# A change to a kernel

A Trainium2 kernel in raw Bass. Each change is traced through the code before it is run; then its result is given, and at the end why.

## The inputs

From the reference program:

~~~python
kernel_name = 'mk_gnn_preln_d2_gnn_r32_af7b15'
~~~

The reference program's inputs, by name, type and shape:

~~~text
x: float32 [3125, 256]
src: int32 [53125]
dst: int32 [53125]
edge_type_2: int32 [53125]
edge_weight: float32 [53125]
L0_gnn_w1: float32 [256, 256]
L0_gnn_gamma1: float32 [256]
L0_gnn_beta1: float32 [256]
L0_gnn_w2: float32 [256, 256]
L0_gnn_eps_weight: float32 [1]
L0_gnn_gamma_h: float32 [256]
L0_gnn_beta_h: float32 [256]
L1_gnn_W_rel: float32 [2, 256, 256]
L1_gnn_b_rel: float32 [2, 256]
L1_gnn_W_ih: float32 [1024, 256]
L1_gnn_b_ih: float32 [1024]
L1_gnn_b_hh: float32 [1024]
L1_gnn_W1: float32 [128, 256]
L1_gnn_b1: float32 [128]
L1_gnn_W2: float32 [128, 128]
L1_gnn_b2: float32 [128]
L1_gnn_W3: float32 [256, 128]
L1_gnn_b3: float32 [256]
~~~

## The kernel

This version passes the check below. Parts that the changes do not touch are left out, as marked.

~~~python
from contextlib import ExitStack
import numpy as np
import concourse.bass as bass
from concourse import mybir
F32 = mybir.dt.float32
BF16 = mybir.dt.bfloat16
I32 = mybir.dt.int32
ALU = mybir.AluOpType
ACT = mybir.ActivationFunctionType
AX_X = mybir.AxisListType.X
ds = bass.ds
P = 128
N = 3125
D = 256
E = 53125
CH = 13
G = 32
GP = G + 2
EG = CH * P
NPAD = G * EG - E
T = 25
TB = 5
NB = T // TB
BN = TB * P
NP = T * P
RUNS = G // 2
BLK = 196
LAST = N - (RUNS - 1) * BLK
HB = BLK // 2
LASTH = LAST - HB
AGW = N + P + 11
EPS = 1e-5
assert NPAD >= 0 and RUNS * BLK >= N and AGW >= N + P and T * P >= N
assert GP * CH >= G * CH
EARLY = (("eps", 1), ("ident", P), ("iota", P), ("lim", G), ("bih", 6), ("bhh", 6))
LATE = (
# ... lines 37 to 39 left out
def columns(names):
    out, at = {}, 0
    for name, n in names:
        out[name] = (at, at + n)
        at += n
    return out, at
EARLY_COLS, NEARLY = columns(EARLY)
LATE_COLS, NLATE = columns(LATE)
class Steps:
    def __init__(self, eng, sem):
        self.eng, self.sem, self.base, self.n = eng, sem, 0, 0
    def mark(self, ins):
        ins.then_inc(self.sem, 1)
        self.n += 1
    def sync(self):
        self.eng.wait_ge(self.sem, self.base + self.n)
    def enter(self, turn, per):
        self.before = self.base + self.n
        self.per = per
        self.base, self.n = turn * per + self.before, 0
    def leave(self, turns):
        assert self.n == self.per, (self.n, self.per)
        self.base, self.n = self.before + turns * self.per, 0
def wait_alone(eng, sem, value):
    eng.wait_ge(sem, value)
    eng.nop(nofuse=True)
def free_at_first(eng, *sems):
    for s in sems:
        eng.nop(nofuse=True).then_inc(s, 1)
def build(nc, x, edges, weights, firsts, early, late, out):
    tab = nc.dram_tensor("ln_table", (NP, D), F32, kind="Internal").ap()
    mtab = nc.dram_tensor("message_table", (2 * NP, D), F32, kind="Internal").ap()
    x1d = nc.dram_tensor("layer0_out", (NP, D), F32, kind="Internal").ap()
    with ExitStack() as ctx:
        def sb(name, shape, dt=F32):
            return ctx.enter_context(nc.sbuf_tensor(name, shape, dt))
        def sem(name):
            return ctx.enter_context(nc.semaphore(name))
        ps = ctx.enter_context(nc.psum_tensor("ps", [P, 8, 512], F32))
        early_sb = sb("early_sb", [P, NEARLY])
        late_sb = sb("late_sb", [P, NLATE])
        xh = sb("xh", [P, T, D])
        h0 = sb("h0", [P, T, D])
        h0t = sb("h0t", [P, 2, NP])
        nodes = sb("nodes", [P, 2, AGW])
        deg = sb("deg", [P, AGW])
        msg = sb("msg", [P, 2 * CH, D])
        oh = sb("oh", [P, 2 * CH, P])
        ohb = sb("ohb", [P, 2 * CH, P], BF16)
        ed = sb("ed", [P, GP, 3, CH], I32)
        ew = sb("ew", [P, GP, CH])
        st = sb("st", [P, 2, 3, CH], I32)
        stw = sb("stw", [P, 2, CH])
        bi = sb("bi", [P, GP], I32)
        ones = sb("ones", [P, P], BF16)
        onef = sb("onef", [P, 1])
        yb = sb("yb", [P, 2, BLK])
        lst = sb("lst", [P, TB, 6])
        lm = sb("lm", [P, NB, 6, TB])
        zst = sb("zst", [P, 2, RUNS, 6])
        yst = sb("yst", [P, 2, RUNS, 6])
        bnv = sb("bnv", [P, 2, 2, 2])
        bns = sb("bns", [P, 2, 4, 2])
        bg = sb("bg", [P, 6])
        tmp = sb("tmp", [P, G * CH])
        tmp2 = sb("tmp2", [P, G * CH])
        cnt = sb("cnt", [P, 4])
        badi = sb("badi", [1, 1], I32)
        epsc = sb("epsc", [P, 1])
        woff = sb("woff", [P, 1])
        flat = h0t[:, :, :].rearrange("p h n -> p (h n)")
        r_sb = flat[:, 0:2 * BN].rearrange("p (h n) -> p h n", h=2)
        h1 = flat[:, 2 * BN:4 * BN].rearrange("p (t d) -> p t d", t=TB)
        h1t = sb("h1t", [P, 2, BN])
# ... lines 114 to 116 left out
        def view(n, parts=P):
            nonlocal at
            at += n
            return flat[0:parts, at - n:at]
# ... lines 121 to 126 left out
        def col(name):
            if name in EARLY_COLS:
                return early_sb[:, slice(*EARLY_COLS[name])]
            return late_sb[:, slice(*LATE_COLS[name])]
        w1 = col("w1").rearrange("p (i o) -> p i o", i=2)
        w2 = col("w2").rearrange("p (i o) -> p i o", i=2)
# ... lines 133 to 136 left out
        brel = col("brel").rearrange("p (r h) -> p r h", r=2)
        brow = col("brow").rearrange("p (r d) -> p r d", r=2)
        ident, iota = col("ident"), col("iota")
        s_xin = [sem(f"s_xin{b}") for b in range(NB)]
        s_par, s_late, s_edge = sem("s_par"), sem("s_late"), sem("s_edge")
        s_dve, s_act = sem("s_dve"), sem("s_act")
        s_const = sem("s_const")
        s_var, s_std, s_rstd, s_h0, s_tab = (sem(n) for n in ("s_var", "s_std", "s_rstd", "s_h0", "s_tab"))
        s_tr, s_h0t = sem("s_tr"), sem("s_h0t")
        s_st = [sem(f"s_st{h}") for h in range(2)]
        s_oh = [sem(f"s_oh{h}") for h in range(2)]
        s_slot = [sem(f"s_slot{k}") for k in range(2 * CH)]
        s_sum = [sem(f"s_sum{h}") for h in range(2)]
        s_add = [sem(f"s_add{h}") for h in range(2)]
        s_cnt, s_cntp, s_flag = sem("s_cnt"), sem("s_cntp"), sem("s_flag")
        zs = {n: sem("z_" + n) for n in ("yb", "mm", "cp", "st", "degm", "degs")}
        s_bn = [sem(f"s_bn{k}") for k in range(2)]
# ... lines 154 to 156 left out
        s_w2 = [sem(f"s_w2{k}") for k in range(2)]
        s_y = [sem(f"s_y{k}") for k in range(2)]
        s_r, s_ta, s_x1, s_var1, s_std1, s_rstd1, s_h1, s_tb, s_h1t = (
            sem(n) for n in ("s_r", "s_ta", "s_x1", "s_var1", "s_std1", "s_rstd1", "s_h1", "s_tb", "s_h1t"))
        s_l1, s_hid, s_l2, s_l2a, s_m, s_mtab, s_x1d, s_zero = (
            sem(n) for n in ("s_l1", "s_hid", "s_l2", "s_l2a", "s_m", "s_mtab", "s_x1d", "s_zero"))
        ms = {n: sem("m_" + n) for n in (
            "gmm", "gact", "c", "tc", "hn", "w1", "a1", "w2", "a2", "w3", "out", "xb", "st0", "st1")}
        g_slot = [sem(f"g_slot{c}") for c in range(CH)]
        g_st, g_oh, g_sum, g_add, g_off = (
            sem(n) for n in ("g_st", "g_oh", "g_sum", "g_add", "g_off"))
        def branch(eng, general, ordered):
            eng.wait_ge(s_flag, 1)
            outside = eng.value_load(badi[0:1, 0:1], min_val=0, max_val=1 << 17)
            with eng.If(outside > 0):
                general()
            with eng.Else():
                ordered()
        def windows(eng, layer, group, window=None):
            with eng.Fori(0, T) as w:
                if window:
                    window(w)
                with eng.Fori(0, G) as g:
                    group(w, g, w * G + g + layer * T * G)
        block = ctx.enter_context(nc.Block())
        @block.sync
        def _(sp):
            for b in range(NB):
                sp.dma_start(xh[:, b * TB:(b + 1) * TB, :],
                             x[b * BN:(b + 1) * BN, :].rearrange("(t p) d -> p t d", p=P)).then_inc(s_xin[b], 16)
            sp.wait_ge(s_xin[NB - 1], 16)
            sp.dma_start(late_sb[:, :], late).then_inc(s_late, 16)
            for b in range(NB):
                sp.wait_ge(s_h0, b + 1)
                sp.dma_start(tab[b * BN:(b + 1) * BN, :].rearrange("(t p) d -> p t d", p=P),
                             h0[:, b * TB:(b + 1) * TB, :]).then_inc(s_tab, 16)
            with sp.Fori(0, NB) as b:
                sp.wait_ge(s_x1, b + 1)
                sp.dma_start(x1d[ds(b * BN, BN), :].rearrange("(t p) d -> p t d", p=P),
                             xh[:, ds(b * TB, TB), :]).then_inc(s_x1d, 16)
                sp.wait_ge(s_m, (b + 1) * TB)
                for r in range(2):
                    sp.dma_start(mtab[ds(b * BN + r * NP, BN), :].rearrange("(t p) d -> p t d", p=P),
                                 mst[:, :, r, :]).then_inc(s_mtab, 16)
            def load_rows(n):
                sp.dma_start(xb[:, :, :], x1d[ds(n * BLK, BLK), :].rearrange("(a p) d -> p a d", p=HB)
                             ).then_inc(ms["xb"], 16)
            sp.wait_ge(s_x1d, 16 * NB)
            with sp.Fori(0, RUNS - 1) as n:
                load_rows(n)
                sp.wait_ge(ms["out"], n + 1)
                sp.dma_start(out[ds(n * BLK, BLK), :].rearrange("(a p) d -> p a d", p=HB),
                             ost[:, :, :]).then_inc(ms["st0"], 16)
            load_rows(RUNS - 1)
            sp.wait_ge(ms["out"], RUNS)
            at = (RUNS - 1) * BLK
            sp.dma_start(out[at:at + HB, :], ost[:, 0, :]).then_inc(ms["st1"], 16)
            sp.dma_start(out[at + HB:N, :], ost[0:LASTH, 1, :]).then_inc(ms["st1"], 16)
            sp.wait_ge(ms["st0"], 16 * (RUNS - 1) + 1)
            sp.wait_ge(ms["st1"], 32)
        @block.gpsimd
        def _(pool):
            pool.memset(ones[:, :], 1.0)
            pool.memset(onef[:, :], 1.0)
            pool.memset(epsc[:, :], EPS)
            pool.memset(deg[:, :], 0.0).then_inc(s_const, 1)
            def gathers(h, turn, table, row, written):
                pool.wait_ge(*written)
                wait_alone(pool, s_st[h], turn + 1)
                for c in range(CH):
                    pool.indirect_dma_start(
                        msg[:, h * CH + c, :], None, table,
                        bass.IndirectOffsetOnAxis(ap=st[:, h, row, c:c + 1], axis=0)
                    ).then_inc(s_slot[h * CH + c], 16)
            def gather_all(layer, table, written):
                def group(w, g, t):
                    pool.wait_ge(*written)
                    wait_alone(pool, g_st, t + 1)
                    for c in range(CH):
                        pool.indirect_dma_start(
                            msg[:, c, :], None, table,
                            bass.IndirectOffsetOnAxis(ap=st[:, 0, layer, c:c + 1], axis=0)).then_inc(g_slot[c], 16)
                windows(pool, layer, group)
            def gather_runs(layer, table, written):
                with pool.Fori(0, RUNS) as i:
                    for h in range(2):
                        gathers(h, i + (RUNS + 1 - h) * layer, table, layer, written)
            for layer, table, written in ((0, tab, (s_tab, 16 * NB)), (1, mtab, (s_mtab, 32 * NB + 1))):
                branch(pool, lambda: gather_all(layer, table, written), lambda: gather_runs(layer, table, written))
        @block.tensor
        def _(pe):
            pe.wait_ge(s_const, 1)
            pe.wait_ge(s_cnt, 1)
            pe.matmul(ps[0:1, 5, 0:1], cnt[:, 2:3], onef[:, :], start=True, stop=True).then_inc(s_cntp, 1)
            pe.wait_ge(s_par, 16)
            for t in range(T):
                if t % TB == 0:
                    pe.wait_ge(s_h0, t // TB + 1)
                if t >= 2:
                    pe.wait_ge(s_h0t, t - 1)
                for h in range(2):
                    last = pe.transpose(ps[:, 3 + t % 2, h * P:(h + 1) * P], h0[:, t, h * P:(h + 1) * P], ident)
                last.then_inc(s_tr, 1)
            pe.wait_ge(s_late, 16)
            free_at_first(pe, s_y[0], s_y[1], s_l2a)
            def products(h, turn, layer, chunks):
                if chunks[0] == 0:
                    pe.wait_ge(s_oh[h], turn + (1 - h) * layer + 1)
                    pe.wait_ge(s_add[h], turn)
                last = chunk_products(h, layer, chunks, s_slot, turn * 16 + 16)
                if chunks[-1] == CH - 1:
                    last.then_inc(s_sum[h], 1)
# ... lines 269 to 280 left out
            def sum_all(layer):
                def group(w, g, t):
                    pe.wait_ge(g_oh, t + 1)
                    chunk_products(0, layer, range(CH), g_slot, t * 16 + 16).then_inc(g_sum, 1)
                windows(pe, layer, group)
            def z_mm(n, w):
                pe.wait_ge(zs["yb"], n + 1)
                for o in range(2):
                    for i in range(2):
                        last = pe.matmul(ps[:, 2, o * BLK:o * BLK + w], w1[:, i, o * P:(o + 1) * P], yb[:, i, 0:w],
                                         start=(i == 0), stop=(i == 1), skip_group_check=True)
                last.then_inc(zs["mm"], 1)
            early, late = list(range(6)), list(range(6, CH))
            def edge_loop(layer, dense):
                o = layer * RUNS
                full = early + late
                products(0, o, layer, full)
                products(1, o, layer, full)
                products(0, 1 + o, layer, full)
                with pe.Fori(1, RUNS - 1) as i:
                    dense(i - 1, BLK, lambda part: products(1, i + o, layer, part), i + o + 1, None)
                    products(0, i + o + 1, layer, full)
                dense(RUNS - 2, BLK, lambda part: products(1, RUNS - 1 + o, layer, part), RUNS + o, None)
                dense(RUNS - 1, LAST, None, RUNS + o, RUNS + o)
            def dense0(n, w, more, added_a, added_b):
                if more:
                    more(early)
                z_mm(n, w)
                if more:
                    more(late)
            def general0():
                sum_all(0)
                with pe.Fori(0, RUNS - 1) as n:
                    z_mm(n, BLK)
                z_mm(RUNS - 1, LAST)
            branch(pe, general0, lambda: edge_loop(0, dense0))
            def w2_mm(n, turn, k, w):
                pe.wait_ge(s_hr, n + 1)
                pe.wait_ge(s_y[k], turn + 1)
                for o in range(2):
                    for i in range(2):
                        last = pe.matmul(ps[:, 6 + k, o * BLK:o * BLK + w], w2[:, i, o * P:(o + 1) * P],
                                         nodes[:, i, ds(n * BLK, w)], start=(i == 0), stop=(i == 1),
                                         skip_group_check=True)
                last.then_inc(s_w2[k], 1)
# ... lines 326 to 330 left out
            def to_nodes(b):
                pe.wait_ge(s_r, b + 1)
                pe.wait_ge(s_h1t, b)
                for t in range(TB):
                    for h in range(2):
                        last = pe.transpose(ps[:, 3 + t // 2, (t % 2) * D + h * P:(t % 2) * D + (h + 1) * P],
                                            r_sb[:, h, t * P:(t + 1) * P], ident)
                last.then_inc(s_ta, 1)
            def to_features(b):
                pe.wait_ge(s_h1, b + 1)
                pe.wait_ge(s_x1, b + 1)
                for t in range(TB):
                    for h in range(2):
                        last = pe.transpose(ps[:, 3 + t // 2, (t % 2) * D + h * P:(t % 2) * D + (h + 1) * P],
                                            h1[:, t, h * P:(h + 1) * P], ident)
                last.then_inc(s_tb, 1)
            def first_mm(b):
                pe.wait_ge(s_h1t, b + 1)
                k = 0
                for r in range(2):
                    for o in range(2):
                        for c in range(2):
# ... lines 353 to 359 left out
                            k += 1
            def second_mm(b, tiles):
                pe.wait_ge(s_hid, b * 8 + 8)
                for t in tiles:
                    pe.wait_ge(s_l2a, b * TB + (t - 1 if t >= 2 else 0) + 1)
                    for r in range(2):
                        for i in range(2):
                            last = pe.matmul(ps[:, t % 2, r * D:(r + 1) * D], hid[:, r, i, t * P:(t + 1) * P],
                                             wrel[:, r, i, :], start=(i == 0), stop=(i == 1), skip_group_check=True)
                    last.then_inc(s_l2, 1)
# ... lines 370 to 410 left out
            def general1():
                sum_all(1)
                pe.wait_ge(g_add, 2 * T * G)
                with pe.Fori(0, RUNS - 1) as n:
                    dense1(n, BLK, None, None, None)
                dense1(RUNS - 1, LAST, None, None, None)
            branch(pe, general1, lambda: edge_loop(1, dense1))
        @block.scalar
        def _(act):
            act.dma_start(ed[:, :, :, :], edges).then_inc(s_edge, 16)
            act.dma_start(bi[:, :], firsts).then_inc(s_edge, 16)
            act.dma_start(ew[:, :, :], weights).then_inc(s_edge, 16)
            act.dma_start(early_sb[:, :], early).then_inc(s_par, 16)
            act.wait_ge(s_const, 1)
            def spread(b, k, var, done, count):
                act.wait_ge(var, count)
                act.activation(lm[:, k, 3, :], lm[:, k, 2, :], ACT.Sqrt, bias=epsc[:, 0:1]).then_inc(done, 1)
            def normal0(b):
                act.wait_ge(s_rstd, b + 1)
                for t in range(TB):
                    last = act.activation(h0[:, b * TB + t, :], xh[:, b * TB + t, :], ACT.Relu,
                                          bias=lm[:, b, 5, t:t + 1], scale=lm[:, b, 4, t:t + 1])
                last.then_inc(s_h0, 1)
            spread(0, 0, s_var, s_std, 1)
            for b in range(NB):
                if b + 1 < NB:
                    spread(b + 1, b + 1, s_var, s_std, b + 2)
                normal0(b)
            act.wait_ge(s_par, 16)
            for t in range(T):
                act.wait_ge(s_tr, t + 1)
                act.activation(h0t[:, :, t * P:(t + 1) * P],
                               ps[:, 3 + t % 2, 0:2 * P].rearrange("p (h n) -> p h n", h=2), ACT.Copy,
                               scale=col("eps")[:, 0:1]).then_inc(s_h0t, 1)
            def z_act(n, w):
                act.wait_ge(zs["degm"], n + 1)
                act.activation(deg[:, ds(n * BLK, w)], deg[:, ds(n * BLK, w)], ACT.Sqrt).then_inc(zs["degs"], 1)
                act.wait_ge(zs["mm"], n + 1)
                act.activation(nodes[:, :, ds(n * BLK, w)],
                               ps[:, 2, 0:2 * BLK].rearrange("p (h n) -> p h n", h=2)[:, :, 0:w],
                               ACT.Copy).then_inc(zs["cp"], 1)
# ... lines 452 to 454 left out
            def bn_std(k):
                act.wait_ge(s_bnv[k], 1)
                act.activation(bns[:, k, 0, :], bnv[:, k, :, 1], ACT.Sqrt, bias=epsc[:, 0:1]).then_inc(s_bnd[k], 1)
            act.wait_ge(s_late, 16)
            bn_std(0)
            act.wait_ge(s_bn[0], 1)
            def relu_z(n, w):
                for h in range(2):
                    last = act.activation(nodes[:, h, ds(n * BLK, w)], nodes[:, h, ds(n * BLK, w)], ACT.Relu,
                                          bias=bns[:, 0, 3, h:h + 1], scale=bns[:, 0, 2, h:h + 1])
                last.then_inc(s_hr, 1)
# ... lines 466 to 470 left out
            def relu_y(b):
                act.wait_ge(s_ta, b)
                for h in range(2):
                    last = act.activation(r_sb[:, h, :], nodes[:, h, ds(b * BN, BN)], ACT.Relu,
                                          bias=bns[:, 1, 3, h:h + 1], scale=bns[:, 1, 2, h:h + 1])
                last.then_inc(s_r, 1)
            def normal1(b, tiles):
                if tiles[0] == 0:
                    act.wait_ge(s_rstd1, b + 1)
                    act.wait_ge(s_tb, b)
                for t in tiles:
                    last = act.activation(h1[:, t, :], xh[:, ds(b * TB + t, 1), :].rearrange("p a d -> p (a d)"),
                                          ACT.Relu, bias=lm[:, 0, 5, t:t + 1], scale=lm[:, 0, 4, t:t + 1])
                if tiles[-1] == TB - 1:
                    last.then_inc(s_h1, 1)
            def hidden(b, ks):
                for k in ks:
                    r, o, c = k // 4, k // 2 % 2, k % 2
                    act.wait_ge(s_l1, b * 8 + k + 1)
                    act.activation(hid[:, r, o, c * (BN // 2):(c + 1) * (BN // 2)], ps[:, 6 + k % 2, 0:BN // 2],
                                   ACT.Relu, bias=brel[:, r, o:o + 1]).then_inc(s_hid, 1)
            def message_relu(b):
                for t in range(TB):
                    act.wait_ge(s_l2a, b * TB + t + 2)
                    act.activation(mst[:, t, :, :], mst[:, t, :, :], ACT.Relu).then_inc(s_m, 1)
            relu_y(0)
            spread(0, 0, s_var1, s_std1, 1)
            normal1(0, list(range(TB)))
            relu_y(1)
            def message_turn(b, ahead):
                hidden(b, [0, 1, 2, 3, 4, 5])
                spread(b + 1, 0, s_var1, s_std1, b + 2)
                hidden(b, [6])
                normal1(b + 1, [0, 1, 2])
                hidden(b, [7])
                normal1(b + 1, [3, 4])
                if ahead:
                    relu_y(b + 2)
                message_relu(b)
# ... lines 510 to 514 left out
            def mlp_act(n, w):
# ... lines 516 to 522 left out
                act.wait_ge(ms["w1"], n + 1)
                act.activation(mm1[:, 0:w], ps[:, 2, 0:w], ACT.Relu, bias=col("b1")).then_inc(ms["a1"], 1)
                act.wait_ge(ms["w2"], n + 1)
                act.activation(mm2[:, 0:w], ps[:, 2, BLK:BLK + w], ACT.Relu, bias=col("b2")).then_inc(ms["a2"], 1)
            with act.Fori(0, RUNS - 1) as n:
                mlp_act(n, BLK)
            mlp_act(RUNS - 1, LAST)
        @block.vector
        def _(dve):
            own = Steps(dve, s_dve)
            free_at_first(dve, s_mtab, ms["st0"])
            dve.memset(nodes[:, :, :], 0.0)
            dve.wait_ge(s_edge, 48)
            dve.scalar_tensor_tensor(out=ed[:, :, 1, :], in0=ed[:, :, 1, :], scalar=float(NP), in1=ed[:, :, 0, :],
                                     op0=ALU.mult, op1=ALU.add)
            own.mark(dve.tensor_tensor(ed[:, :, 2, :].bitcast(F32), ed[:, :, 2, :],
                                       bi[:, :].rearrange("p (g o) -> p g o", o=1).broadcast_to([P, GP, CH]),
                                       ALU.subtract))
            rel = ed[:, 0:G, 2, :].bitcast(F32)
            dve.wait_ge(s_par, 16)
            own.sync()
            t1 = tmp[:, :].rearrange("p (g c) -> p g c", g=G)
            t2 = tmp2[:, :].rearrange("p (g c) -> p g c", g=G)
            own.mark(dve.tensor_scalar(t1, rel, 0.0, None, ALU.is_lt))
            own.sync()
            own.mark(dve.scalar_tensor_tensor(out=t2, in0=rel, scalar=float(P - 1), in1=t1, op0=ALU.is_gt,
                                              op1=ALU.add))
            own.sync()
            dve.reduce_sum(cnt[:, 0:1], tmp2[:, :], axis=AX_X)
            own.mark(dve.tensor_tensor(tmp[:, 0:G], bi[:, 0:G], col("lim"), ALU.is_lt))
            own.sync()
            own.mark(dve.reduce_sum(cnt[:, 1:2], tmp[:, 0:G], axis=AX_X))
            own.sync()
            dve.tensor_tensor(cnt[:, 2:3], cnt[:, 0:1], cnt[:, 1:2], ALU.add).then_inc(s_cnt, 1)
            def row_moments(k, var):
                me, mo, ve, vo = lst[:, :, 1], lst[:, :, 4], lst[:, :, 2], lst[:, :, 5]
                own.sync()
                dve.tensor_tensor(lm[:, k, 0, :], me, mo, ALU.add)
                dve.tensor_tensor(lm[:, k, 1, :], me, mo, ALU.subtract)
                own.mark(dve.tensor_tensor(lm[:, k, 2, :], ve, vo, ALU.add))
                own.sync()
                dve.tensor_scalar(lm[:, k, 0, :], lm[:, k, 0, :], 0.5, None, ALU.mult)
                own.mark(dve.scalar_tensor_tensor(out=lm[:, k, 1, :], in0=lm[:, k, 1, :], scalar=D / 4.0,
                                                  in1=lm[:, k, 1, :], op0=ALU.mult, op1=ALU.mult))
                own.sync()
                own.mark(dve.tensor_tensor(lm[:, k, 2, :], lm[:, k, 2, :], lm[:, k, 1, :], ALU.add))
                own.sync()
                dve.tensor_scalar(lm[:, k, 2, :], lm[:, k, 2, :], 1.0 / D, None, ALU.mult).then_inc(var, 1)
            def row_scales(k, std, count, done):
                dve.wait_ge(std, count)
                own.mark(dve.reciprocal(lm[:, k, 4, :], lm[:, k, 3, :]))
                own.sync()
                dve.scalar_tensor_tensor(out=lm[:, k, 5, :], in0=lm[:, k, 0, :], scalar=-1.0, in1=lm[:, k, 4, :],
                                         op0=ALU.mult, op1=ALU.mult).then_inc(done, 1)
            for b in range(NB):
                dve.wait_ge(s_xin[b], 16)
                for t in range(TB):
                    last = dve.bn_stats(lst[:, t, :], xh[:, b * TB + t, :])
                own.mark(last)
                row_moments(b, s_var)
                if b >= 1:
                    row_scales(b - 1, s_std, b, s_rstd)
                else:
                    dve.wait_ge(s_cntp, 1)
                    dve.tensor_scalar(badi[:, :], ps[0:1, 5, 0:1], -float(NPAD), None, ALU.add).then_inc(s_flag, 1)
            row_scales(NB - 1, s_std, NB, s_rstd)
            def stage(h, turn, g, layer):
                if layer == 0:
                    dve.tensor_copy(stw[:, h, :], ew[:, ds(g, 1), :].rearrange("p a c -> p (a c)"))
                dve.tensor_copy(st[:, h, :, :], ed[:, ds(g, 1), :, :].rearrange("p a k c -> p (a k) c")
                                ).then_inc(s_st[h], 1)
                dve.wait_ge(s_st[h], turn + (1 - h) * layer + 1)
                one_hots(h, layer).then_inc(s_oh[h], 1)
            def one_hots(h, layer):
                rel = st[:, h, 2, :].bitcast(F32)
                for c in range(CH):
                    k = h * CH + c
                    if layer == 0:
                        dve.tensor_scalar(oh[:, k, :], iota[:, 0:P], rel[:, c:c + 1], stw[:, h, c:c + 1],
                                          ALU.is_equal, ALU.mult)
                        last = dve.tensor_scalar(ohb[:, k, :], iota[:, 0:P], rel[:, c:c + 1], None, ALU.is_equal)
                    else:
                        last = dve.tensor_scalar(oh[:, k, :], iota[:, 0:P], rel[:, c:c + 1], None, ALU.is_equal)
                return last
            def add(h, turn, g, layer):
                dve.wait_ge(s_sum[h], turn + 1)
                base = dve.value_load(bi[0:1, ds(g, 1)], min_val=0, max_val=N - 1)
                dve.wait_ge(s_add[1 - h], turn + h)
                if layer == 0:
                    dve.tensor_tensor(deg[:, ds(base, P)], deg[:, ds(base, P)], ps[:, h, 2 * P:3 * P], ALU.add)
                win = nodes[:, :, ds(base, P)]
                dve.tensor_tensor(win, win, ps[:, h, 0:2 * P].rearrange("p (h n) -> p h n", h=2), ALU.add
                                  ).then_inc(s_add[h], 1)
            def z_in(n, w, general=False):
                if general:
                    dve.wait_ge(g_add, T * G)
                elif w == BLK:
                    dve.wait_ge(s_add[0], n + 2)
                else:
                    dve.wait_ge(s_add[1], RUNS)
                dve.tensor_tensor(yb[:, :, 0:w], nodes[:, :, ds(n * BLK, w)], h0t[:, :, ds(n * BLK, w)],
                                  ALU.add).then_inc(zs["yb"], 1)
                d = deg[:, ds(n * BLK, w)]
                dve.tensor_scalar(d, d, 1.0, None, ALU.max).then_inc(zs["degm"], 1)
            def z_out(n, w, general=False):
                wait_alone(dve, zs["degs"], n + 1)
                d = deg[:, ds(n * BLK, w)]
                dve.reciprocal(d, d)
                wait_alone(dve, zs["cp"], n + 1)
                for h in range(2):
                    last = dve.bn_stats(zst[:, h, ds(n, 1), :].rearrange("p a s -> p (a s)"),
                                        nodes[:, h, ds(n * BLK, w)])
                last.then_inc(zs["st"], 1)
            def edge_loop(layer, before, after, per):
                o = layer * RUNS
                stage(0, o, 0, layer)
                stage(1, o, 1, layer)
                if layer == 0:
                    residual_and_biases()
                else:
                    dve.wait_ge(s_late, 16)
                add(0, o, 0, layer)
                stage(0, 1 + o, 2, layer)
                add(1, o, 1, layer)
                stage(1, 1 + o, 3, layer)
                add(0, 1 + o, 2, layer)
                stage(0, 2 + o, 4, layer)
                with dve.Fori(1, RUNS - 1) as i:
                    own.enter(i - 1, per)
                    before(i - 1, BLK)
                    add(1, i + o, i * 2 + 1, layer)
                    stage(1, i + o + 1, i * 2 + 3, layer)
                    after(i - 1, BLK)
                    add(0, i + o + 1, i * 2 + 2, layer)
                    stage(0, i + o + 2, i * 2 + 4, layer)
                    own.leave(RUNS - 2)
                before(RUNS - 2, BLK)
                add(1, RUNS - 1 + o, G - 1, layer)
                after(RUNS - 2, BLK)
                before(RUNS - 1, LAST)
                after(RUNS - 1, LAST)
            def general(layer, before, after):
                at_branch = own.base, own.n
                if layer == 0:
                    residual_and_biases()
                dve.memset(woff[:, :], -float(P)).then_inc(g_off, 1)
                def window(w):
                    dve.wait_ge(g_off, w + layer * (T + 1) + 1)
                    dve.tensor_scalar(woff[:, :], woff[:, :], float(P), None, ALU.add).then_inc(g_off, 1)
                    wait_alone(dve, g_off, w + layer * (T + 1) + 2)
                def group(w, g, t):
                    dve.tensor_copy(stw[:, 0, :], ew[:, ds(g, 1), :].rearrange("p a c -> p (a c)"))
                    dve.scalar_tensor_tensor(
                        out=st[:, 0, 2, :].bitcast(F32),
                        in0=ed[:, ds(g, 1), 2, :].rearrange("p a c -> p (a c)").bitcast(F32), scalar=woff[:, 0:1],
                        in1=bi[:, ds(g, 1)].broadcast_to([P, CH]), op0=ALU.subtract, op1=ALU.add)
                    dve.tensor_copy(st[:, 0, 0:2, :], ed[:, ds(g, 1), 0:2, :].rearrange("p a k c -> p (a k) c")
                                    ).then_inc(g_st, 1)
                    dve.wait_ge(g_st, t + 1)
                    one_hots(0, layer).then_inc(g_oh, 1)
                    dve.wait_ge(g_sum, t + 1)
                    if layer == 0:
                        d = deg[:, ds(w * P, P)]
                        dve.tensor_tensor(d, d, ps[:, 0, 2 * P:3 * P], ALU.add)
                    win = nodes[:, :, ds(w * P, P)]
                    dve.tensor_tensor(win, win, ps[:, 0, 0:2 * P].rearrange("p (h n) -> p h n", h=2), ALU.add
                                      ).then_inc(g_add, 1)
                    wait_alone(dve, g_add, t + 1)
                windows(dve, layer, group, window)
                with dve.Fori(0, RUNS - 1) as n:
                    own.enter(n, layer)
                    before(n, BLK, True)
                    after(n, BLK, True)
                    own.leave(RUNS - 1)
                before(RUNS - 1, LAST, True)
                after(RUNS - 1, LAST, True)
                own.base, own.n = at_branch
            def residual_and_biases():
                dve.wait_ge(s_h0, NB)
                for b in range(NB):
                    sl = slice(b * TB, (b + 1) * TB)
                    last = dve.tensor_tensor(xh[:, sl, :], xh[:, sl, :], h0[:, sl, :], ALU.add)
                own.mark(last)
                own.mark(dve.tensor_tensor(bg[:, :], col("bih"), col("bhh"), ALU.add))
            branch(dve, lambda: general(0, z_in, z_out), lambda: edge_loop(0, z_in, z_out, 0))
            dve.wait_ge(zs["st"], RUNS)
            dve.wait_ge(s_late, 16)
            def bn_scales(k, stats, gamma, beta):
                own.sync()
                for h in range(2):
                    last = dve.bn_aggr(bnv[:, k, h, :], stats[:, h, :, :].rearrange("p r s -> p (r s)"))
                last.then_inc(s_bnv[k], 1)
                dve.wait_ge(s_bnd[k], 1)
                own.mark(dve.reciprocal(bns[:, k, 1, :], bns[:, k, 0, :]))
                own.sync()
                own.mark(dve.tensor_tensor(bns[:, k, 2, :], bns[:, k, 1, :], gamma, ALU.mult))
                own.sync()
                own.mark(dve.tensor_tensor(bns[:, k, 1, :], bnv[:, k, :, 0], bns[:, k, 2, :], ALU.mult))
                own.sync()
                dve.tensor_tensor(bns[:, k, 3, :], beta, bns[:, k, 1, :], ALU.subtract).then_inc(s_bn[k], 1)
            bn_scales(0, zst, col("g1"), col("be1"))
            def y_out(n, turn, k, w):
                dve.wait_ge(s_w2[k], turn + 1)
                y = nodes[:, :, ds(n * BLK, w)]
                d = deg[:, ds(n * BLK, w)]
                both = ps[:, 6 + k, 0:2 * BLK].rearrange("p (h n) -> p h n", h=2)[:, :, 0:w]
                d2 = d.rearrange("p (o n) -> p o n", o=1).broadcast_to([P, 2, w])
                dve.tensor_tensor(y, both, d2, ALU.mult).then_inc(s_y[k], 1)
                wait_alone(dve, s_y[k], turn + 2)
                for h in range(2):
                    last = dve.bn_stats(yst[:, h, ds(n, 1), :].rearrange("p a s -> p (a s)"),
                                        nodes[:, h, ds(n * BLK, w)])
                own.mark(last)
            with dve.Fori(0, RUNS // 2 - 1) as j:
                own.enter(j, 2)
                for k in range(2):
                    y_out(j * 2 + k, j, k, BLK)
                own.leave(RUNS // 2 - 1)
            y_out(RUNS - 2, RUNS // 2 - 1, 0, BLK)
            y_out(RUNS - 1, RUNS // 2 - 1, 1, LAST)
            bn_scales(1, yst, col("gh"), col("beh"))
            banks = ((0, 2, 3), (2, 2, 4), (4, 1, 5))
            def residual(b):
                dve.wait_ge(s_ta, b + 1)
                for t, k, bank in banks:
                    rows = xh[:, ds(b * TB + t, k), :]
                    last = dve.tensor_tensor(rows, rows, ps[:, bank, 0:k * D].rearrange("p (t d) -> p t d", t=k),
                                             ALU.add)
                last.then_inc(s_x1, 1)
                dve.wait_ge(s_x1, b + 1)
                wait_alone(dve, s_h1, b)
                for t in range(TB):
                    last = dve.bn_stats(lst[:, t, :], xh[:, ds(b * TB + t, 1), :].rearrange("p a d -> p (a d)"))
                own.mark(last)
                row_moments(0, s_var1)
                row_scales(0, s_std1, b + 1, s_rstd1)
            def features(b):
                dve.wait_ge(s_tb, b + 1)
                for t, k, bank in banks:
                    last = dve.tensor_copy(
                        h1t[:, :, t * P:(t + k) * P].rearrange("p h (t n) -> p t h n", t=k),
                        ps[:, bank, 0:k * D].rearrange("p (t h n) -> p t h n", t=k, h=2))
                last.then_inc(s_h1t, 1)
            def message_bias(b, tiles):
                if tiles[0] == 0:
                    dve.wait_ge(s_mtab, b * 32 + 1)
                for t in tiles:
                    dve.wait_ge(s_l2, b * TB + t + 1)
                    dve.tensor_tensor(mst[:, t, :, :], ps[:, t % 2, :].rearrange("p (r d) -> p r d", r=2), brow,
                                      ALU.add).then_inc(s_l2a, 1)
            residual(0)
            features(0)
            with dve.Fori(0, NB - 1) as b:
# ... lines 776 to 780 left out
                own.leave(NB - 1)
            dve.wait_ge(s_r, NB)
            own.mark(dve.memset(nodes[:, :, :], 0.0))
            message_bias(NB - 1, list(range(TB)))
            def mlp_in(n, w, general=False):
                dve.wait_ge(ms["gact"], n + 1)
                dve.tensor_tensor(cc[:, 0, :, 0:w], gat[:, 0:2, 0:w], gat[:, 2:4, 0:w], ALU.mult
                                  ).then_inc(ms["c"], 1)
                dve.wait_ge(ms["tc"], n + 1)
                dve.tensor_tensor(cc[:, 2, :, 0:w], gat[:, 4:6, 0:w], cc[:, 1, :, 0:w], ALU.mult
                                  ).then_inc(ms["hn"], 1)
# ... lines 792 to 804 left out
def kernel(**inputs):
# ... lines 806 to 808 left out
    def chunks(a, fill):
        full = np.full(GP * EG, fill, a.dtype)
        full[:E] = a
        return full.reshape(GP, CH, P).transpose(2, 0, 1)
    edges = np.stack([chunks(g["src"], 0), chunks(g["edge_type_2"], 0), chunks(g["dst"], -1)], axis=2)
    firsts = np.zeros(GP, np.int32)
    firsts[:G] = g["dst"][::EG]
    def halves(w):
        return np.ascontiguousarray(w.T).reshape(-1, P, w.shape[0]).transpose(1, 0, 2).reshape(P, -1)
    def cols(v):
        return v.reshape(-1, P).T
# ... lines 820 to 836 left out
    def packed(cols, n):
        a = np.zeros((P, n), np.float32)
        for name, (i, j) in cols.items():
            a[:, i:j] = pieces[name]
        return a
# ... lines 842 to 852 left out
    args = [nc.dram_tensor("in_" + n, a.shape, mybir.dt.from_np(a.dtype), kind="ExternalInput").ap()
            for n, a in arrays.items()]
    out = nc.dram_tensor("out", (N, D), F32, kind="ExternalOutput").ap()
# ... lines 856 to 859 left out
~~~

## The check

Each version is built for the chip and then run in the instruction-level simulator with its race detector on. The run must end, and the outputs must be finite and agree with the reference within bounds. A version can fail by a data race, a semaphore race, a deadlock, NaN or inf, wrong values, a read of memory that it has not written, or a refusal by the build. The simulator fills memory that was never written with NaN and refuses most reads of bytes that still belong to an earlier tile.

## Change 1, to the kernel above

~~~diff
--- before.py
+++ after.py
@@ -23,6 +23,7 @@
 NB = T // TB
 BN = TB * P
 NP = T * P
+STORES = [(b * TB, TB) for b in range(NB - 1)] + [(T - TB, TB - 2), (T - 2, 2)]
 RUNS = G // 2
 BLK = 196
 LAST = N - (RUNS - 1) * BLK
@@ -94,7 +95,7 @@
         ones = sb("ones", [P, P], BF16)
         onef = sb("onef", [P, 1])
         yb = sb("yb", [P, 2, BLK])
-        lst = sb("lst", [P, TB, 6])
+        lst = sb("lst", [P, NB, TB, 6])
         lm = sb("lm", [P, NB, 6, TB])
         zst = sb("zst", [P, 2, RUNS, 6])
         yst = sb("yst", [P, 2, RUNS, 6])
@@ -140,8 +141,8 @@
         s_xin = [sem(f"s_xin{b}") for b in range(NB)]
         s_par, s_late, s_edge = sem("s_par"), sem("s_late"), sem("s_edge")
         s_dve, s_act = sem("s_dve"), sem("s_act")
-        s_const = sem("s_const")
-        s_var, s_std, s_rstd, s_h0, s_tab = (sem(n) for n in ("s_var", "s_std", "s_rstd", "s_h0", "s_tab"))
+        s_const, s_pool = sem("s_const"), sem("s_pool")
+        s_lst, s_var, s_std, s_rstd, s_h0, s_tab = (sem(n) for n in ("s_lst", "s_var", "s_std", "s_rstd", "s_h0", "s_tab"))
         s_tr, s_h0t = sem("s_tr"), sem("s_h0t")
         s_st = [sem(f"s_st{h}") for h in range(2)]
         s_oh = [sem(f"s_oh{h}") for h in range(2)]
@@ -172,6 +173,18 @@
                 general()
             with eng.Else():
                 ordered()
+        def row_moments(eng, own, k, var):
+            me, mo, ve, vo = lst[:, k, :, 1], lst[:, k, :, 4], lst[:, k, :, 2], lst[:, k, :, 5]
+            eng.tensor_tensor(lm[:, k, 0, :], me, mo, ALU.add)
+            eng.tensor_tensor(lm[:, k, 1, :], me, mo, ALU.subtract)
+            own.mark(eng.tensor_tensor(lm[:, k, 2, :], ve, vo, ALU.add))
+            own.sync()
+            eng.tensor_scalar(lm[:, k, 0:2, :], lm[:, k, 0:2, :], 0.5, None, ALU.mult)
+            own.mark(eng.tensor_scalar(lm[:, k, 2, :], lm[:, k, 2, :], 1.0 / D, None, ALU.mult))
+            own.sync()
+            own.mark(eng.tensor_tensor(lm[:, k, 1, :], lm[:, k, 1, :], lm[:, k, 1, :], ALU.mult))
+            own.sync()
+            eng.tensor_tensor(lm[:, k, 2, :], lm[:, k, 2, :], lm[:, k, 1, :], ALU.add).then_inc(var, 1)
         def windows(eng, layer, group, window=None):
             with eng.Fori(0, T) as w:
                 if window:
@@ -184,12 +197,14 @@
             for b in range(NB):
                 sp.dma_start(xh[:, b * TB:(b + 1) * TB, :],
                              x[b * BN:(b + 1) * BN, :].rearrange("(t p) d -> p t d", p=P)).then_inc(s_xin[b], 16)
-            sp.wait_ge(s_xin[NB - 1], 16)
+            sp.dma_start(ed[:, :, :, :], edges).then_inc(s_edge, 16)
+            sp.dma_start(bi[:, :], firsts).then_inc(s_edge, 16)
+            sp.dma_start(ew[:, :, :], weights).then_inc(s_edge, 16)
+            for t, k in STORES:
+                sp.wait_ge(s_h0, t + k)
+                sp.dma_start(tab[t * P:(t + k) * P, :].rearrange("(t p) d -> p t d", p=P),
+                             h0[:, t:t + k, :]).then_inc(s_tab, 16)
             sp.dma_start(late_sb[:, :], late).then_inc(s_late, 16)
-            for b in range(NB):
-                sp.wait_ge(s_h0, b + 1)
-                sp.dma_start(tab[b * BN:(b + 1) * BN, :].rearrange("(t p) d -> p t d", p=P),
-                             h0[:, b * TB:(b + 1) * TB, :]).then_inc(s_tab, 16)
             with sp.Fori(0, NB) as b:
                 sp.wait_ge(s_x1, b + 1)
                 sp.dma_start(x1d[ds(b * BN, BN), :].rearrange("(t p) d -> p t d", p=P),
@@ -220,6 +235,10 @@
             pool.memset(onef[:, :], 1.0)
             pool.memset(epsc[:, :], EPS)
             pool.memset(deg[:, :], 0.0).then_inc(s_const, 1)
+            pool_own = Steps(pool, s_pool)
+            for b in range(NB):
+                pool.wait_ge(s_lst, b + 1)
+                row_moments(pool, pool_own, b, s_var)
             def gathers(h, turn, table, row, written):
                 pool.wait_ge(*written)
                 wait_alone(pool, s_st[h], turn + 1)
@@ -241,7 +260,7 @@
                 with pool.Fori(0, RUNS) as i:
                     for h in range(2):
                         gathers(h, i + (RUNS + 1 - h) * layer, table, layer, written)
-            for layer, table, written in ((0, tab, (s_tab, 16 * NB)), (1, mtab, (s_mtab, 32 * NB + 1))):
+            for layer, table, written in ((0, tab, (s_tab, 16 * len(STORES))), (1, mtab, (s_mtab, 32 * NB + 1))):
                 branch(pool, lambda: gather_all(layer, table, written), lambda: gather_runs(layer, table, written))
         @block.tensor
         def _(pe):
@@ -250,14 +269,12 @@
             pe.matmul(ps[0:1, 5, 0:1], cnt[:, 2:3], onef[:, :], start=True, stop=True).then_inc(s_cntp, 1)
             pe.wait_ge(s_par, 16)
             for t in range(T):
-                if t % TB == 0:
-                    pe.wait_ge(s_h0, t // TB + 1)
+                pe.wait_ge(s_h0, t + 1)
                 if t >= 2:
                     pe.wait_ge(s_h0t, t - 1)
                 for h in range(2):
                     last = pe.transpose(ps[:, 3 + t % 2, h * P:(h + 1) * P], h0[:, t, h * P:(h + 1) * P], ident)
                 last.then_inc(s_tr, 1)
-            pe.wait_ge(s_late, 16)
             free_at_first(pe, s_y[0], s_y[1], s_l2a)
             def products(h, turn, layer, chunks):
                 if chunks[0] == 0:
@@ -297,6 +314,7 @@
                 products(0, o, layer, full)
                 products(1, o, layer, full)
                 products(0, 1 + o, layer, full)
+                pe.wait_ge(s_late, 16)
                 with pe.Fori(1, RUNS - 1) as i:
                     dense(i - 1, BLK, lambda part: products(1, i + o, layer, part), i + o + 1, None)
                     products(0, i + o + 1, layer, full)
@@ -310,6 +328,7 @@
                     more(late)
             def general0():
                 sum_all(0)
+                pe.wait_ge(s_late, 16)
                 with pe.Fori(0, RUNS - 1) as n:
                     z_mm(n, BLK)
                 z_mm(RUNS - 1, LAST)
@@ -417,25 +436,22 @@
             branch(pe, general1, lambda: edge_loop(1, dense1))
         @block.scalar
         def _(act):
-            act.dma_start(ed[:, :, :, :], edges).then_inc(s_edge, 16)
-            act.dma_start(bi[:, :], firsts).then_inc(s_edge, 16)
-            act.dma_start(ew[:, :, :], weights).then_inc(s_edge, 16)
             act.dma_start(early_sb[:, :], early).then_inc(s_par, 16)
             act.wait_ge(s_const, 1)
             def spread(b, k, var, done, count):
                 act.wait_ge(var, count)
                 act.activation(lm[:, k, 3, :], lm[:, k, 2, :], ACT.Sqrt, bias=epsc[:, 0:1]).then_inc(done, 1)
-            def normal0(b):
-                act.wait_ge(s_rstd, b + 1)
-                for t in range(TB):
-                    last = act.activation(h0[:, b * TB + t, :], xh[:, b * TB + t, :], ACT.Relu,
-                                          bias=lm[:, b, 5, t:t + 1], scale=lm[:, b, 4, t:t + 1])
-                last.then_inc(s_h0, 1)
+            def normal0(b, tiles):
+                for t in tiles:
+                    act.activation(h0[:, b * TB + t, :], xh[:, b * TB + t, :], ACT.Relu,
+                                   bias=lm[:, b, 5, t:t + 1], scale=lm[:, b, 4, t:t + 1]).then_inc(s_h0, 1)
             spread(0, 0, s_var, s_std, 1)
             for b in range(NB):
+                act.wait_ge(s_rstd, b + 1)
+                normal0(b, [0, 1, 2])
                 if b + 1 < NB:
                     spread(b + 1, b + 1, s_var, s_std, b + 2)
-                normal0(b)
+                normal0(b, [3, 4])
             act.wait_ge(s_par, 16)
             for t in range(T):
                 act.wait_ge(s_tr, t + 1)
@@ -531,13 +547,26 @@
         def _(dve):
             own = Steps(dve, s_dve)
             free_at_first(dve, s_mtab, ms["st0"])
-            dve.memset(nodes[:, :, :], 0.0)
+            def row_scales(k, std, count, done):
+                dve.wait_ge(std, count)
+                own.mark(dve.reciprocal(lm[:, k, 4, :], lm[:, k, 3, :]))
+                own.sync()
+                dve.scalar_tensor_tensor(out=lm[:, k, 5, :], in0=lm[:, k, 0, :], scalar=-1.0, in1=lm[:, k, 4, :],
+                                         op0=ALU.mult, op1=ALU.mult).then_inc(done, 1)
+            for b in range(NB):
+                dve.wait_ge(s_xin[b], 16)
+                for t in range(TB):
+                    last = dve.bn_stats(lst[:, b, t, :], xh[:, b * TB + t, :])
+                last.then_inc(s_lst, 1)
+                if b >= 1:
+                    row_scales(b - 1, s_std, b, s_rstd)
             dve.wait_ge(s_edge, 48)
             dve.scalar_tensor_tensor(out=ed[:, :, 1, :], in0=ed[:, :, 1, :], scalar=float(NP), in1=ed[:, :, 0, :],
                                      op0=ALU.mult, op1=ALU.add)
             own.mark(dve.tensor_tensor(ed[:, :, 2, :].bitcast(F32), ed[:, :, 2, :],
                                        bi[:, :].rearrange("p (g o) -> p g o", o=1).broadcast_to([P, GP, CH]),
                                        ALU.subtract))
+            row_scales(NB - 1, s_std, NB, s_rstd)
             rel = ed[:, 0:G, 2, :].bitcast(F32)
             dve.wait_ge(s_par, 16)
             own.sync()
@@ -554,38 +583,8 @@
             own.mark(dve.reduce_sum(cnt[:, 1:2], tmp[:, 0:G], axis=AX_X))
             own.sync()
             dve.tensor_tensor(cnt[:, 2:3], cnt[:, 0:1], cnt[:, 1:2], ALU.add).then_inc(s_cnt, 1)
-            def row_moments(k, var):
-                me, mo, ve, vo = lst[:, :, 1], lst[:, :, 4], lst[:, :, 2], lst[:, :, 5]
-                own.sync()
-                dve.tensor_tensor(lm[:, k, 0, :], me, mo, ALU.add)
-                dve.tensor_tensor(lm[:, k, 1, :], me, mo, ALU.subtract)
-                own.mark(dve.tensor_tensor(lm[:, k, 2, :], ve, vo, ALU.add))
-                own.sync()
-                dve.tensor_scalar(lm[:, k, 0, :], lm[:, k, 0, :], 0.5, None, ALU.mult)
-                own.mark(dve.scalar_tensor_tensor(out=lm[:, k, 1, :], in0=lm[:, k, 1, :], scalar=D / 4.0,
-                                                  in1=lm[:, k, 1, :], op0=ALU.mult, op1=ALU.mult))
-                own.sync()
-                own.mark(dve.tensor_tensor(lm[:, k, 2, :], lm[:, k, 2, :], lm[:, k, 1, :], ALU.add))
-                own.sync()
-                dve.tensor_scalar(lm[:, k, 2, :], lm[:, k, 2, :], 1.0 / D, None, ALU.mult).then_inc(var, 1)
-            def row_scales(k, std, count, done):
-                dve.wait_ge(std, count)
-                own.mark(dve.reciprocal(lm[:, k, 4, :], lm[:, k, 3, :]))
-                own.sync()
-                dve.scalar_tensor_tensor(out=lm[:, k, 5, :], in0=lm[:, k, 0, :], scalar=-1.0, in1=lm[:, k, 4, :],
-                                         op0=ALU.mult, op1=ALU.mult).then_inc(done, 1)
-            for b in range(NB):
-                dve.wait_ge(s_xin[b], 16)
-                for t in range(TB):
-                    last = dve.bn_stats(lst[:, t, :], xh[:, b * TB + t, :])
-                own.mark(last)
-                row_moments(b, s_var)
-                if b >= 1:
-                    row_scales(b - 1, s_std, b, s_rstd)
-                else:
-                    dve.wait_ge(s_cntp, 1)
-                    dve.tensor_scalar(badi[:, :], ps[0:1, 5, 0:1], -float(NPAD), None, ALU.add).then_inc(s_flag, 1)
-            row_scales(NB - 1, s_std, NB, s_rstd)
+            dve.wait_ge(s_cntp, 1)
+            dve.tensor_scalar(badi[:, :], ps[0:1, 5, 0:1], -float(NPAD), None, ALU.add).then_inc(s_flag, 1)
             def stage(h, turn, g, layer):
                 if layer == 0:
                     dve.tensor_copy(stw[:, h, :], ew[:, ds(g, 1), :].rearrange("p a c -> p (a c)"))
@@ -698,12 +697,14 @@
                 after(RUNS - 1, LAST, True)
                 own.base, own.n = at_branch
             def residual_and_biases():
-                dve.wait_ge(s_h0, NB)
+                dve.memset(nodes[:, :, :], 0.0)
+                dve.wait_ge(s_h0, T)
                 for b in range(NB):
                     sl = slice(b * TB, (b + 1) * TB)
                     last = dve.tensor_tensor(xh[:, sl, :], xh[:, sl, :], h0[:, sl, :], ALU.add)
                 own.mark(last)
                 own.mark(dve.tensor_tensor(bg[:, :], col("bih"), col("bhh"), ALU.add))
+                own.sync()
             branch(dve, lambda: general(0, z_in, z_out), lambda: edge_loop(0, z_in, z_out, 0))
             dve.wait_ge(zs["st"], RUNS)
             dve.wait_ge(s_late, 16)
@@ -723,23 +724,23 @@
             bn_scales(0, zst, col("g1"), col("be1"))
             def y_out(n, turn, k, w):
                 dve.wait_ge(s_w2[k], turn + 1)
-                y = nodes[:, :, ds(n * BLK, w)]
-                d = deg[:, ds(n * BLK, w)]
                 both = ps[:, 6 + k, 0:2 * BLK].rearrange("p (h n) -> p h n", h=2)[:, :, 0:w]
-                d2 = d.rearrange("p (o n) -> p o n", o=1).broadcast_to([P, 2, w])
-                dve.tensor_tensor(y, both, d2, ALU.mult).then_inc(s_y[k], 1)
+                d = deg[:, ds(n * BLK, w)].rearrange("p (o n) -> p o n", o=1).broadcast_to([P, 2, w])
+                dve.tensor_tensor(nodes[:, :, ds(n * BLK, w)], both, d, ALU.mult).then_inc(s_y[k], 1)
+            def y_stats(n, turn, k, w):
                 wait_alone(dve, s_y[k], turn + 2)
                 for h in range(2):
                     last = dve.bn_stats(yst[:, h, ds(n, 1), :].rearrange("p a s -> p (a s)"),
                                         nodes[:, h, ds(n * BLK, w)])
-                own.mark(last)
+                return last
+            y_out(0, 0, 0, BLK)
             with dve.Fori(0, RUNS // 2 - 1) as j:
-                own.enter(j, 2)
                 for k in range(2):
-                    y_out(j * 2 + k, j, k, BLK)
-                own.leave(RUNS // 2 - 1)
-            y_out(RUNS - 2, RUNS // 2 - 1, 0, BLK)
+                    y_out(j * 2 + k + 1, j + k, 1 - k, BLK)
+                    y_stats(j * 2 + k, j, k, BLK)
             y_out(RUNS - 1, RUNS // 2 - 1, 1, LAST)
+            y_stats(RUNS - 2, RUNS // 2 - 1, 0, BLK)
+            own.mark(y_stats(RUNS - 1, RUNS // 2 - 1, 1, LAST))
             bn_scales(1, yst, col("gh"), col("beh"))
             banks = ((0, 2, 3), (2, 2, 4), (4, 1, 5))
             def residual(b):
@@ -752,9 +753,10 @@
                 dve.wait_ge(s_x1, b + 1)
                 wait_alone(dve, s_h1, b)
                 for t in range(TB):
-                    last = dve.bn_stats(lst[:, t, :], xh[:, ds(b * TB + t, 1), :].rearrange("p a d -> p (a d)"))
+                    last = dve.bn_stats(lst[:, 0, t, :], xh[:, ds(b * TB + t, 1), :].rearrange("p a d -> p (a d)"))
                 own.mark(last)
-                row_moments(0, s_var1)
+                own.sync()
+                row_moments(dve, own, 0, s_var1)
                 row_scales(0, s_std1, b + 1, s_rstd1)
             def features(b):
                 dve.wait_ge(s_tb, b + 1)
~~~

### Trace

1. Hunks in order.
 - `STORES` is added: (0,5), (5,5), (10,5), (15,5), (20,3), (23,2).
 - `lst` becomes [P, NB, TB, 6].
 - Semaphores `s_pool` and `s_lst` are new.
 - `row_moments` moves to the outer scope, takes an engine, and has new arithmetic.
 - Sync: edge loads move here, stores follow `STORES`, and the `late_sb` load goes last.
 - Pool: five `row_moments` calls, and the `s_tab` target becomes 16*6.
 - PE: `s_h0` is waited per tile; the `s_late` wait moves into `edge_loop` and `general0`.
 - ACT: `normal0` is split and increments `s_h0` per tile.
 - DVE: statistics come first; the flag is computed after them; the memset of `nodes` moves into `residual_and_biases`, which gains a sync.
 - `y_out` is split, with `y_stats` one block behind. The layer-1 `residual` uses `lst[:, 0]`.

2. Arithmetic of `row_moments`. Before: mean = (me+mo)/2 and variance = (M + (me-mo)²·D/4)/D, with M = ve+vo. After: rows 0 and 1 are halved, row 2 becomes M/D, row 1 is squared to (me-mo)²/4, and the sum is M/D + (me-mo)²/4. The two agree.

3. Is row 0 or row 1 read on Pool before it is written? Only the third `tensor_tensor` is marked. Every core takes its own 16 partitions and runs instructions in order, so its share of the third follows its share of the first two. The Trainium skill's GPSIMD page warns only about a core reading partitions that another core wrote; these operands are same-partition, and `own.sync()` waits on the third op besides. The second stage is the same: `lm[:, k, 0:2, :]` is unmarked, the row 2 scale behind it is marked, and the sync precedes the square. The square is marked and synced before the final add. All operands are SBUF fp32, and the ops are plain `tensor_tensor` and `tensor_scalar` with no PSUM access.

4. Who writes `lst[:, k]` before Pool reads it? DVE runs five `bn_stats(lst[:, b, t, :], ...)`, then `last.then_inc(s_lst, 1)`; Pool waits `s_lst` at b+1. Slots differ per b, so there is no overwrite. Bytes of `lm` differ per k too.

5. Can the layernorm chain deadlock?
 - Trip 0: DVE stats 0 give `s_lst`=1, Pool gives `s_var`=1, and ACT `spread(0...)` gives `s_std`=1.
 - DVE b=1: stats 1, then `row_scales(0)` waits `s_std`≥1 and gives `s_rstd`=1. ACT runs `normal0(0,[0,1,2])`, then `spread(1)` waits `s_var`≥2, which needs only stats 1, already issued.
 - Middle, b=3: `row_scales(2)` waits `s_std`≥3. ACT reached `spread(2)` after `s_rstd`≥2, given at DVE b=2. That is consistent.
 - Last: stats 4, `row_scales(3)`, then `s_edge` 48, then `row_scales(4)` waits `s_std` 5. ACT does `spread(4)` after `s_rstd` 4. ACT b=4 then gets `s_rstd` 5.
 Pool waits for nothing but `s_lst`, and its `s_const` increment precedes that loop. The chain ends.

6. Flag chain: DVE gives `s_cnt` after those, PE answers with `s_cntp`, DVE writes `badi` and gives `s_flag`. PE waits on `s_cnt` before any transpose; ACT waits on `s_tr` only after all `normal0`. No cycle. DVE's wait on `s_cntp` also carries the Pool memset of `deg`, since PE waited `s_const`.

7. Edge data: three sync DMAs give 48, and DVE waits for all 48, a full total, so which DMA finishes first does not matter. Sync waits for `s_h0` only after issuing them, so DVE is not held by itself.

8. Table stores wait `s_h0` ≥ 5, 10, 15, 20, 23, 25. ACT increments once per tile, in tile order: 3 then 2 in each block. Six stores give 96, and Pool waits `16 * len(STORES)` = 96. All 25 tiles are covered. PE's `s_h0` ≥ t+1 matches tile t. `residual_and_biases` waits `s_h0` ≥ T = 25, so ACT has read all of `xh` before it is overwritten. The old units (5) appear in no printed wait any more.

9. `late_sb`: is a late column read before its load? PE's first use is `w1` in `z_mm`, reached through `dense` inside or after the Fori, after `pe.wait_ge(s_late, 16)`; `general0` waits likewise. The body of `chunk_products` is left out. ACT and DVE keep their own waits before `bn_std` and `bn_scales`. The `bih`, `bhh`, `ident`, `iota` and `eps` columns are early. The load itself is only issued behind the earlier stores and their `s_h0` waits.

10. The `nodes` memset: in `edge_loop` it runs after the two `stage` calls and before the first `add`; in `general` before `windows`. It is followed by marked ops on DVE and `own.sync()`, so the first `win` add comes after completion. Nothing on ACT or PE reads `nodes` before an add, since `z_in` waits `s_add` or `g_add`.

11. Step counts. `residual_and_biases` still marks twice, and `general` restores `at_branch`, so both branches leave two marks. Layer-1 `row_moments` marks three times, as the old one did; `residual` stays at 1+3+1 = 5, so the `leave` assertion for the left-out loop lines still gets the old count. On Pool, s_pool grows by 3 per b, with no Fori around it.

12. `y_out` pipeline, RUNS=16, loop j = 0..6. Before it: out(0, turn 0, bank 6).
 - j=0: out(1, turn 0, bank 7), stats(0) waits `s_y[0]`≥2; out(2, turn 1, bank 6), stats(1) waits `s_y[1]`≥2.
 - j=3: out(7, turn 3), stats(6) waits `s_y[0]`≥5; out(8, turn 4), stats(7).
 - j=6: out(13, turn 6), stats(12); out(14, turn 7), stats(13).
 - After: out(15, turn 7, width 185), stats(14) and stats(15) wait 9.
 PE seeds `s_y` with 1 each, so out at turn u raises it to u+2, exactly what stats wait for; the next increment of that semaphore is issued after that stats wait. All 16 blocks are covered once.

13. Does running ahead stall PE or hit a bank? `w2_mm` waits `s_y[k]` ≥ turn+1, which `out` gives without stats. It writes bank 6+k only after the prior read of that bank. `out` waits `s_w2[k]` ≥ turn+1. No cycle, no collision.

14. `own.mark` now covers only the last stats. The Vector pages warn that a read-after-write needs a semaphore; `bn_aggr` follows `own.sync()` on that last stats, with earlier ones ahead of it in the strict FIFO.

15. Space: `lst` grows by 480 bytes. The total includes left-out columns and is not formed.

16. Weighing: no printed line gives a fault. The riskiest new access is Pool reading `lst` and writing `lm` for ACT and DVE; `pool.wait_ge(s_lst, b + 1)`, the three `own.sync()` calls and `.then_inc(var, 1)` close it. The forecast is that the version passes, with residual risk in unseen lines.

Verdict before the run: it passes the check (chance of passing: 85 in 100).

### Result

The version passed the check.

## Why change 1 passed

A near version failed with a data race:

~~~text
RaceCondition: Single-core race (core 0)
READ(nodes) without proper synchronization with prior op WRITE(nodes) which is DVE instruction #101, but this READ is only synchronized with DVE instructions through #74.
Prior Instruction I-2540 : DVE Memset out=[dt.float32@nodes_set:[[6528, 128], [1, 6528]]] mode=Const constant=0 
Current Instruction I-2564 : DVE TensorTensor out=[dt.float32@nodes_set:R[DVE_tmp_2565][[6528, 128], [3264, 2], [1, 128]]] in=[dt.float32@nodes_set:R[DVE_tmp_2565][[6528, 128], [3264, 2], [1, 128]], dt.float32@ps_set:[[4096, 128], [1, 256]]] op=AluOpType.add  update:S[s_add0]++1
~~~

From that version to this one:

~~~diff
--- before.py
+++ after.py
@@ -705,4 +705,5 @@
                 own.mark(last)
                 own.mark(dve.tensor_tensor(bg[:, :], col("bih"), col("bhh"), ALU.add))
+                own.sync()
             branch(dve, lambda: general(0, z_in, z_out), lambda: edge_loop(0, z_in, z_out, 0))
             dve.wait_ge(zs["st"], RUNS)
~~~

Most fragile is the clearing of `nodes`. `dve.memset(nodes[:, :, :], 0.0)` moved from the top of the vector block into `residual_and_biases`, directly ahead of the first `add`. In the kernel before the change it stood before a marked op on `ed` and an `own.sync()`, so every later DVE access was ordered after it.

At the new place nothing before the first `add` waits on it. Of the waits there, `dve.wait_ge(s_sum[h], turn + 1)` goes back to one-hots issued before the memset, and the one on `s_add[1 - h]` asks for 0 at the first `add`, so it holds nothing; the early `own` syncs are earlier still. The message fits: the `TensorTensor` that updates `s_add0` touches `nodes` after Memset #101, but is "only synchronized with DVE instructions through #74". Counting only DVE's data ops in code order puts the memset at #101 and, at #74, the copy into `st[:, 1]` in the second `stage` call, which DVE itself waits for on `s_st[1]`.

The versions differ in one line, `own.sync()` after the marked `bg` sum. It waits for a mark issued after the memset on the same engine, so it covers the memset too. `general` calls the same function before its windows, so that branch has the line as well.

The deciding rule, that program order on DVE does not by itself order a write before a later access, comes from the message; the Trainium skill's VectorE page says the same of a same-engine read-after-write. Harm on a chip from the near version was not run: the page says one intervening DVE op removed the stale read, and several stand here.

The trace in hindsight. The forecast was right. Step 10 decided it: it names "marked ops on DVE and `own.sync()`" as the order between the memset and the first `win` add, which is the line the near version lacks. It names the line without testing what would remain if it were missing; step 16 ranked the Pool access to `lst` and `lm` as riskier.

Step 5 is false in "Pool waits for nothing but `s_lst`": `row_moments` also waits on `s_pool`, in three `own.sync()` calls per block, each met by Pool's own earlier mark. The chain still ends.

Step 9 rested partly on the left-out `chunk_products`, step 11 on the left-out layer-1 loop body, step 15 on an unformed total. The pass settles those for the simulator and build only.

To carry over. When a clear of a buffer is moved later on an engine, to just before its first read-modify-write, check for an explicit drain between the two, or for a semaphore wait that the increment of the clear itself or of a later compute instruction on that engine must meet.
